# A change to a kernel

A Trainium2 kernel in raw Bass. Each change is traced through the code before it is run; then its result is given, and at the end why.

## The inputs

From the reference program:

~~~python
kernel_name = 'mk_xattn_ffn_d2_seqx_r4_3f2755'
~~~

The reference program's inputs, by name, type and shape:

~~~text
x: float32 [16, 128, 512]
ctx_2048: float32 [16, 128, 512]
L0_xattn_w_in: float32 [384, 128]
L0_xattn_b_in: float32 [384]
L0_xattn_w_out: float32 [128, 128]
L0_xattn_b_out: float32 [128]
L0_xattn_w_ct: float32 [128, 128]
L0_xattn_b_ct: float32 [128]
L0_ffn_weight1: bfloat16 [1408, 512]
L0_ffn_weight2: bfloat16 [1408, 512]
L0_ffn_weight3: bfloat16 [512, 1408]
L1_xattn_wq: float32 [512, 512]
L1_xattn_bq: float32 [512]
L1_xattn_wkv: float32 [1024, 512]
L1_xattn_bkv: float32 [1024]
L1_xattn_wp: float32 [512, 512]
L1_xattn_bp: float32 [512]
L1_ffn_gate_w: float32 [32, 512]
L1_ffn_bias: float32 [32]
L1_ffn_w_gate: float32 [32, 256, 512]
L1_ffn_w_up: float32 [32, 256, 512]
L1_ffn_w_down: float32 [32, 512, 256]
L1_ffn_sg: float32 [256, 512]
L1_ffn_su: float32 [256, 512]
L1_ffn_sd: float32 [512, 256]
~~~

## The kernel

This version passes the check below. Parts that the changes do not touch are left out, as marked.

~~~python
import math
from contextlib import ExitStack
import concourse.bass as bass
from concourse import mybir
ALU = mybir.AluOpType
ACT = mybir.ActivationFunctionType
AX = mybir.AxisListType
F32 = mybir.dt.float32
F16 = mybir.dt.float16
BF16 = mybir.dt.bfloat16
U32 = mybir.dt.uint32
P = 128
NB, S, D = 16, 128, 512
# ... lines 14 to 16 left out
BAND = 64
WIN = P + 2 * BAND
QT = D // P
# ... lines 20 to 49 left out
def phase_layer0_attention(nc, T, I):
# ... lines 51 to 58 left out
    ident, identb = T["ident"], T["identb"]
# ... lines 60 to 67 left out
    mask = sb("band_mask", [P, 2, WIN], BF16)
# ... lines 69 to 77 left out
    va = sb("v_ones", [P, 2, QT, H0, 2 * D0], F32)
    mx = sb("row_max", [P, 2, 4 * QT], F32)
    mparts = sb("max_parts", [16, 2, P], BF16)
    pt = sb("probs_t", [P, 8, 2, WIN], F32)
    oc = sb("o_cols", [P, D], F32)
    rs = sb("o_recip", [P, 16], F32)
    on = sb("o_rows", [P, QT, H0 * D0], F32)
# ... lines 85 to 91 left out
    sca = sb("sc_blocks", [SBP, 3, 2, BLK], BF16)
    scf = sb("sc_work", [SBP, 3, 2, BLK], F32)
    sums = sb("sc_sums", [P, 3], F32)
    mean = sb("sc_mean", [P, 3], BF16)
    am = sb("sc_am", [SBP, 3, 2], F32)
    qf = sb("sc_qf", [SBP, 3, 2], BF16)
    rqf = sb("sc_rqf", [SBP, 3, 2], F32)
    scb = sb("sc_bf", [SBP, 3, 2, BLK], BF16)
    lvl = sb("nf4_scaled", [P, 2, CH], BF16)
    above = sb("nf4_above", [P, 2, NLV, CH], F16)
    ident16 = sb("ident_f16", [P, P], F16)
    half16 = sb("nf4_half_step", [P, NLV - NDV, P], F16)
    cut = sb("nf4_sign_at", [P, NLV - NDV], F32)
    nmr = sb("neg_mean_rstd", [P, NB, 1], F32)
    rsum = sb("row_sum", [P, NB, 1], F32)
    negmean = sb("neg_mean", [P, NB, 1], F32)
    sqsum = sb("square_sum", [P, NB, 1], F32)
    unread = sb("unread", [P, 2, D], BF16)
    fold = sb("nf4_fold", [P, MBLK // P // 2, BLK], BF16)
    masked = sb("masked_scores", [P, 2, 2, WIN], BF16)
    ones = T["ones"]
    M = [ctx.enter_context(nc.psum_tensor(f"ps_max{k}", [P, 2, WIN], F32)) for k in range(2)]
    SP = [ctx.enter_context(nc.psum_tensor(f"ps_sc{k}", [P, 2, WIN], F32)) for k in range(2)]
    O = ctx.enter_context(nc.psum_tensor("ps_o", [P, D], F32))
    NF = ctx.enter_context(nc.psum_tensor("ps_nf4", [P, CH], F32))
    G = [ctx.enter_context(nc.psum_tensor(f"ps_g{k}", [P, D], F32)) for k in range(2)]
    dr_parts = [nc.dram_tensor(f"dr_parts{k}", [2, 2, 3, P // 2, D], BF16).ap() for k in range(2)]
    dr_max = nc.dram_tensor("dr_max", [4, 2, 16, P], BF16).ap()
    dr_sc = nc.dram_tensor("dr_sc", [3, MBLK], BF16).ap()
    dr_rep = nc.dram_tensor("dr_rep", [3, MBLK], BF16).ap()
    s_w, s_wo, s_wn = dma_sem("a_weights"), dma_sem("a_weights_out"), [dma_sem(f"a_nf4_in{m}") for m in range(3)]
    s_x = [dma_sem(f"a_xin{k}") for k in range(len(X_AT) - 1)]
    s_scw, s_scr, s_repw, s_repr = (dma_sem(n) for n in ("a_sc_wr", "a_sc_rd", "a_rep_wr", "a_rep_rd"))
    s_pw = [[dma_sem(f"a_parts_wr{k}{g}") for g in range(2)] for k in range(2)]
    s_ld = [dma_sem("a_stack_g0"), dma_sem("a_stack_g1")]
    s_mw, s_mw0, s_mr0 = dma_sem("a_max_wr"), dma_sem("a_first_max_wr"), dma_sem("a_first_max_rd")
    s_mr = [dma_sem("a_max_rd0"), dma_sem("a_max_rd1")]
    s_ctx = [dma_sem("a_ctx0"), dma_sem("a_ctx1")]
    s_c, s_cx, s_ko, s_sc = sem("a_const"), sem("a_const_pool"), sem("a_k_ones"), sem("a_sc")
    s_st, s_mv, s_std, s_rstd = sem("a_bn"), sem("a_mv"), sem("a_std"), sem("a_rstd")
    s_sum, s_nf = sem("a_sc_sum"), sem("a_nf4")
    s_abs, s_fold, s_am = sem("a_nf4_magnitudes"), sem("a_nf4_fold"), sem("a_block_max")
    s_rs1, s_rs2 = sem("a_row_sum"), sem("a_square_sum")
    s_sg, s_cut, s_nmr = sem("a_nf4_sign"), sem("a_nf4_sign_at"), sem("a_neg_mean_rstd")
    s_i16, s_lv, s_ab, s_lm, s_nw = sem("a_ident_f16"), sem("a_nf4_scaled"), sem("a_nf4_above"), sem("a_nf4_mm"), sem("a_nf4_done")
    s_xn, s_proj, s_p1, s_res, s_p2, s_p3 = (sem(n) for n in
        ("a_xn", "a_proj", "a_part1", "a_resid", "a_part2", "a_part3"))
    s_vp, s_v = sem("a_v_proj"), sem("a_v")
    s_smax, s_mx, s_mT, s_mp = sem("a_smax"), sem("a_max"), sem("a_max_t"), sem("a_max_parts")
    s_s, s_e, s_pv = sem("a_scores"), sem("a_exp"), sem("a_pv")
    s_in, s_pad = sem("a_probs_in_band"), sem("a_probs_pad")
# ... lines 143 to 148 stand in the diff
    def batches(e, body):
        for b in range(2):
            body(0, b, b, b == 0, False, False)
        with nc.Fori(1, NB // 2 - 1, engines=[e.engine], hint_back_edge=True) as j:
            for b in range(2):
                body(j, 2 * j + b, b, False, False, False)
        for b in range(2):
            body(NB // 2 - 1, NB - 2 + b, b, False, True, b == 1)
    def kept(kp):
        return (BAND, 2 * WIN) if kp == 0 else (0, 2 * WIN - BAND)
    def chunk_cols(qt):
        lo, hi = max(0, qt * P - BAND), min(D, qt * P + P + BAND)
        return lo, hi, lo - (qt * P - BAND)
    blocks = [(0, 8), (1, 8), (2, 22)]
    PRODUCTS = [(qst, 0, [(0, 0, 2), (2, 0, 3), (5, 0, 1)]), (kst, 1, [(0, 0, 3), (3, 0, 1), (4, 0, 2)])]
    NF_INC = 4
    MEAN_AT = D - 4
    NSG = NLV - NDV
    nb = CH // BLK
    blocked = lambda t: t.rearrange("p (n k) -> p n k", k=BLK)
    columns = lambda m: blocked(wn[:, bass.ds(m * CH, CH)])
    of_block = lambda t, m: t[:, bass.ds(m * nb, nb)].rearrange("p (n o) -> p n o", o=1).broadcast_to((P, nb, BLK))
    SIGN_AT = [[[8], [9, 10], [], [], [], [11], [12], [13, 14]], [[8], [9], [10], [], [11], [12], [13], [14]]]
    MCOL = MBLK * BLK // P
    MNB = MBLK // P
    PIECES = [(m, lo, lo + MNB // 2, fold[:]) for m in (1, 2) for lo in (0, MNB // 2)]
    def load_x(e, k):
        lo, hi = X_AT[k:k + 2]
        e.dma_start(x[:, lo:hi, :], I["x"][lo:hi].rearrange("b s d -> s b d")).then_inc(s_x[k], 16)
    with nc.Block() as block:
        @block.sync
        def _(sp):
            load_x(sp, 0)
            sp.dma_start(w_in[:], I["w_in_t"].rearrange("e (c o) -> e c o", c=3)).then_inc(s_w, 16)
            sp.dma_start(bias[:, 0:3], I["b_in"]).then_inc(s_w, 16)
            sp.dma_start(bv_row[:], row(I["b_in_row"][2 * P:3 * P])).then_inc(s_w, 16)
            load_x(sp, 1)
            sp.dma_start(bias[:, 3:4], I["b_out"]).then_inc(s_wo, 16)
            sp.dma_start(bias[:, 4:5], I["b_ct"]).then_inc(s_wo, 16)
            sp.dma_start(w_out[:], I["w_out_t"]).then_inc(s_wo, 16)
            sp.dma_start(w_ct[:], I["w_ct"]).then_inc(s_wo, 16)
            def write_parts(i, b):
                sp.wait_ge(s_p1, 2 * i + 2)
                sp.wait_ge(s_p2, 2 * i + 2)
                sp.wait_ge(s_p3, 2 * i + 2)
                for g in range(2):
                    sp.dma_start(dr_parts[b][g].rearrange("a c r t -> r (a c) t"), parts[64 * g:64 * g + 64].rearrange("p a c t -> p (a c) t")).then_inc(s_pw[b][g], 16)
            def load_stack(i, b, g, n):
                sp.wait_ge(s_pw[b][g], n)
                for stack, src, slots in PRODUCTS:
# ... lines 199 to 201 left out
            def max_out(b, g, u):
                sp.wait_ge(s_mp, 2 * u + 2)
                sp.dma_start(dr_max[2 * b + g].rearrange("c a t -> a c t"), mparts[:]).then_inc(s_mw, 16)
# ... lines 205 to 212 left out
            def body(j, i, b, first, last, final):
# ... lines 214 to 219 left out
                if not final:
# ... lines 221 to 224 left out
                if not final:
# ... lines 226 to 231 left out
        def _(pool):
            for m in (ident, identb):
# ... lines 234 to 236 left out
            for m in (ident, identb):
                pool.affine_select(out=m[:], in_=m[:], compare_op=ALU.not_equal, fill=1.0, base=0,
                                   pattern=[[-1, P]], channel_multiplier=1).then_inc(s_cx, 1)
            pool.affine_select(out=mask[:], in_=mask[:], compare_op=ALU.is_ge, fill=NEG, base=0,
                               pattern=[[0, 2], [1, WIN]], channel_multiplier=-1).then_inc(s_cx, 1)
            pool.wait_ge(s_cx, 6)
            pool.affine_select(out=mask[:], in_=mask[:], compare_op=ALU.is_ge, fill=NEG, base=2 * BAND,
                               pattern=[[0, 2], [-1, WIN]], channel_multiplier=1).then_inc(s_cx, 1)
# ... lines 245 to 271 left out
            pool.wait_ge(s_mp, 2)
            pool.dma_start(dr_max[0].rearrange("c a t -> a c t"), mparts[:]).then_inc(s_mw0, 16)
# ... lines 274 to 278 left out
            def band(u, c):
                pool.wait_ge(s_e, 8 * u + c + 1)
                pool.nop(nofuse=True)
                low, high = pt[:, c, :, 0:P], pt[:, c, :, P:WIN]
# ... lines 283 to 286 left out
            def body(j, i, b, first, last, final):
# ... lines 288 to 292 left out
                for c in range(8):
                    band(2 * i + 1, c)
                    if c == 4 and isinstance(i, int) and i == 1:
# ... lines 296 to 301 left out
            pool.memset(pt[:, 0:4, 0, 0:BAND], 0.0).then_inc(s_pad, 1)
            pool.wait_ge(s_pad, 1)
            pool.memset(pt[:, 4:8, 1, WIN - BAND:WIN], 0.0).then_inc(s_pad, 1)
# ... lines 305 to 307 left out
        def _(act):
# ... lines 309 to 315 left out
            def first_part(i, b, k):
                act.wait_ge(s_proj, 2 * i + 1 + k)
                if k == 0 and (not isinstance(i, int) or i > 0):
                    for g in range(2):
                        act.wait_ge(s_pw[1 - b][g], (8 * (i - b) + 16) if b else 8 * i)
                act.activation(parts[:, k, 0, :], G[k][:], ACT.Identity, bias=bias[:, k:k + 1]).then_inc(s_p1, 1)
# ... lines 322 to 342 left out
            def ot_copy(i):
                act.wait_ge(s_ob, i + 1)
                ge(act, s_op, i)
                act.activation(ot[:], G[1][:], ACT.Copy).then_inc(s_otc, 1)
            def relu(i):
                act.wait_ge(s_op, i + 1)
                ge(act, s_y, i)
                act.activation(ro[:], G[0][:], ACT.Relu, bias=bias[:, 3:4]).then_inc(s_ro, 1)
# ... lines 351 to 387 left out
            def body(j, i, b, first, last, final):
                if isinstance(i, int) and i == 1:
# ... lines 390 to 394 left out
                    for k in SIGN_AT[0][c]:
                        nf4_sign(2 * i, 0, k)
                    if c == 2 and not first:
                        o_copy(2 * i - 1, 1)
                    if c in (2, 6) and first:
                        magnitudes(0 if c == 2 else 1)
                    if c in (2, 3) and not last:
                        first_part(i + 2, b, c - 2)
                    if c in (4, 5) and not last:
                        second_part(i + 2, c - 4)
                for c in range(8):
                    exps(2 * i + 1, c)
                    for k in SIGN_AT[1][c]:
                        nf4_sign(2 * i + 1, 1, k)
                    if c in (2, 6) and first:
                        magnitudes(2 if c == 2 else 3)
                    if c == 1 and not first:
                        ot_copy(i - 1)
                    if c == 3:
                        o_copy(2 * i, 0)
                    if c == 4 and not first:
                        relu(i - 1)
            batches(act, body)
            o_copy(2 * NB - 1, 1)
            for k in range(NDV, NLV - 2):
                nf4_sign(NCH - 1, 0, k)
            ot_copy(NB - 1)
            for k in range(NLV - 2, NLV):
                nf4_sign(NCH - 1, 0, k)
            relu(NB - 1)
        @block.tensor
        def _(pe):
            pe.wait_ge(s_w, 16 * 3)
            pe.wait_ge(s_cx, 7)
            pe.wait_ge(s_c, 3)
            def proj(i, b, k):
                if k == 0:
                    pe.wait_ge(s_xn, i + 1)
                pe.matmul(G[k][:], w_in[:, k, :], xn[:, b, :], start=True, stop=True).then_inc(s_proj, 1)
            def proj_v(i, b):
                for t in range(QT):
                    mm = pe.matmul(G[0][:, t * P:(t + 1) * P], xn[:, b, t * P:(t + 1) * P], w_in[:, 2, :], start=True, stop=True)
                mm.then_inc(s_vp, 1)
            def smax(u, b, g, c):
                hp, qt = c // QT, c % QT
                lo, hi, off = chunk_cols(qt)
                m = M[c % 2]
                ge(pe, s_mx, 8 * u + c - 1)
                for k in range(2):
                    h = 4 * g + 2 * hp + k
# ... lines 445 to 453 stand in the diff
                ge(pe, s_e, 8 * u + c - 1)
                s = SP[c % 2]
                for k in range(2):
                    kt = 2 * kp + k
                    lo, hi, off = chunk_cols(kt)
                    mm = pe.matmul(s[:, k, off:off + hi - lo], kst[0:98, b, h, kt * P:(kt + 1) * P],
                                   qst[0:98, b, h, lo:hi], start=True, stop=True)
                mm.then_inc(s_s, 1)
            def pv(u, b, g, kp):
                pe.wait_ge(s_in, 8 * u + 4 * kp + 4)
                if kp == 0:
                    ge(pe, s_oc, u)
                for k in range(2):
                    kt = 2 * kp + k
                    lo, hi, off = chunk_cols(kt)
                    for j in range(4):
                        mm = pe.matmul(O[32 * j:32 * j + 32, lo:hi], va[:, b, kt, 4 * g + j, :],
                                       pt[:, 4 * kp + j, k, off:off + hi - lo],
                                       start=(kt == 0), stop=(kt == QT - 1), skip_group_check=True)
                mm.then_inc(s_pv, 1)
            def o_turn(u):
                pe.wait_ge(s_oc, u + 1)
                for t in range(QT):
                    mm = pe.transpose(G[0][:, t * P:(t + 1) * P], oc[:, t * P:(t + 1) * P], ident[:])
                mm.then_inc(s_oT, 1)
            def o_back(i):
                pe.wait_ge(s_on, 2 * i + 2)
                for t in range(QT):
                    mm = pe.transpose(G[1][:, t * P:(t + 1) * P], on[:, t, :], ident[:])
                mm.then_inc(s_ob, 1)
            def out_proj(i):
                pe.wait_ge(s_otc, i + 1)
                pe.wait_ge(s_on, 2 * i + 2)
                pe.matmul(G[0][:], w_out[:], ot[:], start=True, stop=True).then_inc(s_op, 1)
            def ct(i):
                pe.wait_ge(s_y, i + 1)
                pe.matmul(G[1][:], w_ct[:], yy[:], start=True, stop=True).then_inc(s_ct, 1)
            def nf4_sum(m, g, ks):
                pe.wait_ge(s_ab, NF_INC * m + NF_INC)
                if ks[0] == 0:
                    ge(pe, s_nw, m)
                if NDV in ks:
                    pe.wait_ge(s_sg, NSG * m + NSG)
                for k in ks:
                    mm = pe.matmul(NF[:], ident16[:] if k < NDV else half16[:, k - NDV, :], above[:, g, k, :], start=(k == 0), stop=(k == NLV - 1), skip_group_check=True)
                if ks[-1] == NLV - 1:
                    mm.then_inc(s_lm, 1)
            NF_KS = list(range(NLV))
            NF_AT = [[], [0, 1], [2, 3], [4, 5], [6, 7, 8], [9, 10], [11, 12], [13, 14]]
            def nf4_mean(lo, hi):
                pe.wait_ge(s_sum, 2 * min(lo, 1) + 1)
                pe.matmul(G[0][:, MEAN_AT + lo:MEAN_AT + hi], ones[0:SBP, :], sums[0:SBP, lo:hi], start=True, stop=True).then_inc(s_sum, 1)
            for i in range(2):
                if i == 1:
                    pe.wait_ge(s_v, 1)
                    pe.wait_ge(s_p1, 2)
                    pe.wait_ge(s_res, 2)
                for k in range(2):
                    proj(i, i, k)
                if i == 0:
                    pe.wait_ge(s_p1, 1)
                    pe.wait_ge(s_res, 1)
                    proj_v(0, 0)
            for g in range(2):
                if g == 0:
                    pe.wait_ge(s_res, 4)
                    pe.wait_ge(s_p1, 4)
                pe.wait_ge(s_ld[g], 96)
# ... lines 522 to 528 stand in the diff
                for c in range(8):
# ... lines 530 to 536 stand in the diff
                            pe.wait_ge(s_mr0, 16)
# ... lines 538 to 547 stand in the diff
                        nf4_sum(2 * i - 1, 1, NF_AT[c])
                    if c == 1 and not last:
                        if not first:
                            pe.wait_ge(s_on, 2 * i - 1)
                        else:
# ... lines 553 to 559 stand in the diff
                            pe.wait_ge(s_p1, 2 * i + 5)
                            pe.wait_ge(s_res, 2 * i + 5)
                        else:
                            pe.wait_ge(s_on, 2 * i - 1)
                        proj_v(i + 1, 1 - b)
                    if c == 5:
                        pv(2 * i, b, 0, 0)
                    if c == 6 and not first:
                        if not final:
                            pe.wait_ge(s_v, i + 2)
                        else:
                            pe.wait_ge(s_on, 2 * i - 1)
                        o_turn(2 * i - 1)
                for c in range(8):
                    if c == 0:
# ... lines 575 to 580 stand in the diff
                    scores(2 * i + 1, b, 1, c)
                    if c == 1:
                        if not last:
# ... lines 584 to 606 stand in the diff
                    if c == 5:
                        pv(2 * i + 1, b, 1, 0)
                    if c == 6:
                        if first:
# ... lines 611 to 618 stand in the diff
                        ct(i - 1)
            pe.wait_ge(s_i16, 1 + NSG)
            pe.wait_ge(s_ko, 1)
            pe.wait_ge(s_wo, 16 * 4)
            batches(pe, body)
            i = NB - 1
            pv(2 * i + 1, 1, 1, 1)
            pe.wait_ge(s_on, 2 * i + 1)
            o_turn(2 * i + 1)
            nf4_sum(NCH - 2, 1, NF_KS)
            pe.wait_ge(s_x1, i)
            o_back(i)
            out_proj(i)
            nf4_sum(NCH - 1, 0, NF_KS)
            ct(i)
        @block.vector
        def _(dve):
            dve.memset(T["eps"][:], EPS).then_inc(s_c, 1)
            dve.memset(ones[:], 1.0).then_inc(s_c, 1)
            dve.memset(va[:], 1.0).then_inc(s_c, 1)
            def row_stats(lo, hi):
                for b in range(lo, hi):
                    dve.wait_ge(s_x[[k for k in range(len(X_AT) - 1) if X_AT[k] <= b][-1]], 16)
                    layer_norm_stats(dve, x, b, stats, mv, s_st, s_mv)
            def row_scale(k, lo, hi):
                dve.wait_ge(s_std, k + 2)
                dve.reciprocal(rstd[:, lo:hi], std[:, lo:hi]).then_inc(s_rstd, 1)
                dve.wait_ge(s_rstd, k + 1)
                mean = mv[:, lo:hi, 0:1] if k < 2 else negmean[:, lo:hi]
                dve.scalar_tensor_tensor(out=nmr[:, lo:hi], in0=mean, scalar=-1.0 if k < 2 else 1.0, in1=rstd[:, lo:hi],
                                         op0=ALU.mult, op1=ALU.mult).then_inc(s_nmr, 1)
            row_stats(0, 2)
            row_scale(0, 0, 2)
            def norm_x(i, b):
                ge(dve, s_proj, 2 * i - 2)
                ge(dve, s_vp, i - 1)
                dve.tensor_scalar(xn[:, b, :], x[:, i, :], mv[:, i, 0:1], rstd[:, i, :],
                                  ALU.subtract, ALU.mult).then_inc(s_xn, 1)
            def resid_part(i, k):
                dve.wait_ge(s_p1, 2 * i + k + 1)
                ge(dve, s_p3, 2 * i + k - 1)
                dve.scalar_tensor_tensor(out=resid[:, k, :], in0=G[k][:], scalar=bias[:, k:k + 1],
                                         in1=parts[:, k, 0, :], op0=ALU.add, op1=ALU.subtract).then_inc(s_res, 1)
            def third_part(i, k):
                dve.wait_ge(s_p2, 2 * i + k + 1)
                dve.tensor_tensor(parts[:, k, 2, :], resid[:, k, :], parts[:, k, 1, :], ALU.subtract).then_inc(s_p3, 1)
            def gated(i, b):
                dve.wait_ge(s_ro, i + 1)
                dve.wait_ge(s_ctx[b], 8 * (i - b) + 16)
                ge(dve, s_ct, i)
                dve.tensor_tensor(yy[:], ro[:], ctx_sb[:, b, :], ALU.mult).then_inc(s_y, 1)
            def v_copy(i, b):
                dve.wait_ge(s_vp, i + 1)
                ge(dve, s_pv, 4 * i - 4)
                dve.tensor_tensor(va[:, b, :, :, 0:D0], G[0][:].rearrange("p (t h d) -> p t h d", t=QT, d=D0),
                                  bv_row[:].rearrange("p (o h d) -> p o h d", o=1, d=D0).broadcast_to((P, QT, H0, D0)),
                                  ALU.add).then_inc(s_v, 1)
            def take_max(u, g, c):
                hp, qt = c // QT, c % QT
                lo, hi, off = chunk_cols(qt)
                dve.wait_ge(s_smax, 8 * u + c + 1)
                if c == 0:
                    ge(dve, s_mT, u - 1)
                ge(dve, s_mx, 8 * u + c - 1)
                dve.nop(nofuse=True)
                for k in range(2):
                    at = 8 * hp + QT * k + qt
# ... lines 686 to 701 stand in the diff
                o4 = G[0][:].rearrange("p (a w) -> p a w", w=2 * D0)
                dve.wait_ge(s_oT, u + 1)
                ge(dve, s_on, u)
                dve.reciprocal(rs[:].rearrange("p (a o) -> p a o", o=1), o4[:, :, D0:D0 + 1]).then_inc(s_rs, 1)
                dve.wait_ge(s_rs, u + 1)
                if g == 0:
                    ge(dve, s_ob, i)
                dve.tensor_tensor(on[:, :, 64 * g:64 * g + 64].rearrange("p t (h d) -> p t h d", d=D0),
                                  o4[:, :, 0:D0].rearrange("p (t h) d -> p t h d", t=QT),
                                  rs[:].rearrange("p (t h o) -> p t h o", t=QT, o=1).broadcast_to((P, QT, 4, D0)),
                                  ALU.mult).then_inc(s_on, 1)
            def add_x(i):
                dve.wait_ge(s_ct, i + 1)
                dve.scalar_tensor_tensor(out=x[:, i, :], in0=G[1][:], scalar=bias[:, 4:5], in1=x[:, i, :],
                                         op0=ALU.add, op1=ALU.add).then_inc(s_x1, 1)
            norm_x(0, 0)
            norm_x(1, 1)
            row_stats(2, 4)
            dve.wait_ge(s_cx, 7)
            dve.tensor_copy(ident16[:], ident[:]).then_inc(s_i16, 1)
            for k in range(NDV, NLV):
                dve.tensor_scalar(half16[:, k - NDV, :], ident[:], (LEVELS[k + 1] - LEVELS[k]) / 2, None, ALU.mult).then_inc(s_i16, 1)
                dve.memset(cut[:, k - NDV:k - NDV + 1], -between(STEPS[k])).then_inc(s_cut, 1)
            resid_part(0, 0)
            resid_part(0, 1)
            third_part(0, 0)
            third_part(0, 1)
            v_copy(0, 0)
            def block_max(j):
                m, lo, hi, buf = PIECES[j]
                dve.wait_ge(s_abs, j + 1)
                for t, k in enumerate((BLK // 2, BLK // 4, BLK // 8)):
                    dve.tensor_tensor(buf[:, :, 0:k], buf[:, :, 0:k], buf[:, :, k:2 * k], ALU.max).then_inc(s_fold, 1)
                    dve.wait_ge(s_fold, 3 * j + t + 1)
                dve.tensor_reduce(sc1[:, m * MNB + lo:m * MNB + hi], buf[:, :, 0:BLK // 8], AX.X, ALU.max).then_inc(s_am, 1)
            n = [0]
            def chain(op):
                n[0] += 1
                op.then_inc(s_nf, 1)
                dve.wait_ge(s_nf, n[0])
            def block_recip(lo, hi):
                at = slice(lo * MNB, hi * MNB)
                dve.wait_ge(s_am, 1 if lo == 0 else 5)
                chain(dve.tensor_scalar(rsc1[:, at], sc1[:, at], TINY, None, ALU.max))
                chain(dve.reciprocal(rsc1[:, at], rsc1[:, at]))
            def block_sums(lo, hi):
                dve.wait_ge(s_scr, 16 if lo == 0 else 32)
                dve.tensor_reduce(sums[0:SBP, lo:hi], sca[:, lo:hi].rearrange("p m s k -> p m (s k)"), AX.X, ALU.add).then_inc(s_sum, 1)
            def block_mean(lo, hi):
                dve.wait_ge(s_sum, 2 * min(lo, 1) + 2)
                chain(dve.tensor_scalar(mean[:, lo:hi], G[0][:, MEAN_AT + lo:MEAN_AT + hi], 1.0 / MBLK, None, ALU.mult))
            def block_scales(lo, hi):
                k = hi - lo
                a, f, c, q, rq, t = scb[:, lo:hi], scf[:, lo:hi], sca[:, lo:hi], qf[:, lo:hi], rqf[:, lo:hi], am[:, lo:hi]
                mean_of = mean[0:SBP, lo:hi].rearrange("p (m a b) -> p m a b", a=1, b=1).broadcast_to((SBP, k, 2, BLK))
                bc = lambda v: v.rearrange("p m (s o) -> p m s o", o=1).broadcast_to((SBP, k, 2, BLK))
                chain(dve.tensor_tensor(a, c, mean_of, ALU.subtract))
                chain(dve.tensor_reduce(t, a, AX.X, ALU.max, apply_absolute_value=True))
                chain(dve.reciprocal(t, t))
                chain(dve.tensor_scalar(q, t, 128.0, None, ALU.mult))
                chain(dve.reciprocal(rq, q))
                chain(dve.tensor_tensor(a, a, bc(q), ALU.mult))
                chain(dve.tensor_scalar(f, a, RND, None, ALU.add))
                chain(dve.tensor_scalar(f, f, -RND, 127.0, ALU.add, ALU.min))
                chain(dve.tensor_scalar(f, f, -128.0, None, ALU.max))
                chain(dve.tensor_tensor(a, f, bc(rq), ALU.mult))
                dve.tensor_tensor(a, a, mean_of, ALU.add).then_inc(s_sc, 1)
            dve.wait_ge(s_wn[0], 16)
            dve.tensor_reduce(sc1[:, 0:MNB], blocked(wn[:, 0:MCOL]), AX.X, ALU.max, apply_absolute_value=True).then_inc(s_am, 1)
            resid_part(1, 0)
            resid_part(1, 1)
            third_part(1, 0)
# ... lines 774 to 780 stand in the diff
            block_sums(0, 1)
            block_recip(0, 1)
            def nf4_scale(m, g):
                ge(dve, s_ab, NF_INC * (m - 1))
                ge(dve, s_sg, NSG * (m - 1))
                dve.scalar_tensor_tensor(out=blocked(lvl[:, g, :]), in0=columns(m), scalar=-TINY, in1=of_block(rsc1, m),
                                         op0=ALU.add, op1=ALU.mult).then_inc(s_lv, 1)
            def nf4_compare(m, g, c):
                if c == 0:
                    dve.wait_ge(s_lv, m + 1)
                    ge(dve, s_lm, m - 1)
                if c < 4:
                    for k in range(2 * c, 2 * c + 2):
                        op = dve.tensor_scalar(above[:, g, k, :], lvl[:, g, :], STEPS[k], LEVELS[k + 1] - LEVELS[k], ALU.is_gt, ALU.mult)
                    op.then_inc(s_ab, 1)
            def nf4_weight(m):
                dve.wait_ge(s_lm, m + 1)
                dve.wait_ge(s_repr, 16 if isinstance(m, int) and m < 2 else 48)
                dve.scalar_tensor_tensor(out=columns(m), in0=blocked(NF[:]), scalar=SIGN_BASE, in1=of_block(rep, m),
                                         op0=ALU.add, op1=ALU.mult).then_inc(s_nw, 1)
            nf4_scale(0, 0)
            block_mean(0, 1)
            def body(j, i, b, first, last, final):
                second = isinstance(i, int) and i == 1
# ... lines 805 to 812 stand in the diff
                        v_copy(i + 1, 1 - b)
                    if c in (3, 7) and first:
                        block_max(0 if c == 3 else 1)
                    if c == 5 and first:
                        block_scales(0, 1)
                    if c == 5 and second:
                        block_sums(1, 3)
                        block_recip(1, 3)
                    if c in (6, 7) and not last:
                        third_part(i + 2, c - 6)
                    if c == 7 and not first:
                        o_norm(i - 1, 1)
                    if c == 0:
                        if not first:
                            nf4_weight(2 * i - 2)
                    nf4_compare(2 * i, 0, c)
                    if c == 2:
                        nf4_scale(2 * i + 1, 1)
# ... lines 831 to 838 stand in the diff
                        block_scales(1, 3)
                    if c in (3, 7) and first:
                        block_max(2 if c == 3 else 3)
                    if c == 6 and not first:
                        gated(i - 1, 1 - b)
                    if c == 7:
                        o_norm(i, 0)
                    if c == 0:
                        if not first:
                            nf4_weight(2 * i - 1)
                    nf4_compare(2 * i + 1, 1, c)
                    if c == 2:
                        nf4_scale(2 * i + 2, 0)
                if first:
                    row_scale(2, DVE_ROWS, NB)
                if not first:
                    add_x(i - 1)
            batches(dve, body)
            nf4_weight(NCH - 3)
            o_norm(NB - 1, 1)
            for c in range(8):
                nf4_compare(NCH - 1, 0, c)
            nf4_weight(NCH - 2)
            def next_stats(lo, hi):
                for b in range(lo, hi):
                    dve.bn_stats(T["stats"][:, b, :], x[:, b, :]).then_inc(s_st, 1)
            next_stats(0, 2)
            gated(NB - 1, 1)
            next_stats(2, 4)
            nf4_weight(NCH - 1)
            add_x(NB - 1)
            dve.tensor_reduce(T["wmax"][:], rep[:, 0:2 * MBLK // P].rearrange("p (m k) -> p m k", m=2), AX.X, ALU.max,
                              apply_absolute_value=True).then_inc(s_nw, 1)
    ctx.close()
def layer_norm_stats(dve, x, b, stats, mv, s_st, s_mv):
    dve.bn_stats(stats[:, b, :], x[:, b, :]).then_inc(s_st, 1)
    dve.wait_ge(s_st, b + 1)
    dve.bn_aggr(mv[:, b, :], stats[:, b, :]).then_inc(s_mv, 1)
def attention_weights(nc, ctx, nat):
    sb = lambda n, s, d: ctx.enter_context(nc.sbuf_tensor(n, s, d))
    sem = lambda n: ctx.enter_context(nc.semaphore(n))
    return {
        "bank": ctx.enter_context(nc.psum_tensor("c_r0", [P, D], F32)),
        "nat": nat,
        "int": sb("c_wint", [P, 2, KT, D], BF16),
        "absmax": sb("c_wam", [P, 2, KT], F32),
        "scale": sb("c_wscale", [P, 2, KT], F32),
        "recip": sb("c_wrecip", [P, 2, KT], F32),
        "diag": sb("c_diag", [P, KT, P], F32),
        "kv": sb("c_wkv", [P, KT, 2 * D], F32),
        "bqk": sb("c_bqk", [P, 2 * KT], F32),
# ... lines 890 to 918 left out
def round_attention_weights(dve, W, ident, part):
# ... lines 920 to 938 left out
    elif part == 7:
        for t in range(KT):
            op = dve.tensor_scalar(W["diag"][:, t, :], ident[:], W["scale"][:, 1, t:t + 1], None, ALU.mult)
# ... lines 942 to 944 left out
def phase_layer0_ffn(nc, T, I, W):
# ... lines 946 to 951 left out
    x, wn, ident, identb, ones = T["x"], T["wn"], T["ident"], T["identb"], T["ones"]
# ... lines 953 to 975 left out
    PS = [W["bank"] if k == 5 else T["gate_banks"][k - 6] if k > 5 else ctx.enter_context(nc.psum_tensor(f"f_ps{k}", [P, 512], F32)) for k in range(8)]
# ... lines 977 to 985 left out
    def ge(e, s, val):
        if not isinstance(val, int) or val > 0:
            e.wait_ge(s, val)
# ... lines 989 to 1023 left out
    with nc.Block() as block:
# ... lines 1025 to 1030 left out
        def _(pool):
            pool.tensor_copy(ident16[:], ident[:]).then_inc(s_i16, 1)
# ... lines 1033 to 1038 left out
        def _(pe):
# ... lines 1040 to 1046 left out
            pe.transpose(PS[7][0:2, 0:P], T["wmax"][:], ident[:]).then_inc(s_wmm, 1)
# ... lines 1048 to 1120 left out
        def _(act):
# ... lines 1122 to 1126 left out
            turned = 0
            for p, (what, n, _, _) in enumerate(order):
                if what != "x":
                    turned += 1
                if p == 0:
                    root(0)
                if what == "wa":
                    act.wait_ge(s_wT, turned)
# ... lines 1135 to 1162 left out
        def _(dve):
# ... lines 1164 to 1181 left out
            def split_rows(gi, t):
                i = GT * gi + t
                if not (isinstance(gi, int) and i < 2):
# ... lines 1185 to 1196 left out
            dve.tensor_scalar(wmd[:], ident[0:2, 0:2], wm[:, 0:1], None, ALU.mult).then_inc(s_wm, 1)
# ... lines 1198 to 1211 left out
            turned = 0
            for p, (what, n, _, _) in enumerate(order):
                if what != "x":
                    turned += 1
                if what == "wd":
                    dve.wait_ge(s_wT, turned)
# ... lines 1218 to 1229 left out
            def body(g, last):
                for ft in range(FT):
                    tile(g * FT + ft, ft, ft % 2)
                    if last:
# ... lines 1234 to 1241 left out
                        if 1 <= ft <= WEIGHT_PARTS:
                            round_attention_weights(dve, W, ident, ft - 1)
# ... lines 1244 to 1263 left out
def phase_layer1_attention(nc, T, I, W):
    ctx = ExitStack()
    sb = lambda n, s, d: ctx.enter_context(nc.sbuf_tensor(n, s, d))
    sem = lambda n: ctx.enter_context(nc.semaphore(n))
    x, ident, identb, ones = T["x"], T["ident"], T["identb"], T["ones"]
# ... lines 1269 to 1313 left out
    R = [W["bank"]] + [ctx.enter_context(nc.psum_tensor(f"c_r{k}", [P, D], F32)) for k in range(1, 3)]
# ... lines 1315 to 1318 left out
    s_q, s_qs, s_qb, s_kc, s_v, s_vc = (sem(n) for n in
        ("c_q_mm", "c_q_scale", "c_q_bias", "c_k_copy", "c_v_mm", "c_v_copy"))
    s_S, s_nm, s_ex, s_T, s_pc, s_pv = (sem(n) for n in ("c_scores", "c_max", "c_exp", "c_p_turn", "c_p_copy", "c_pv"))
    s_oc, s_on, s_rs, s_om, s_och, s_oq = (sem(n) for n in ("c_o_copy", "c_o_turn", "c_o_rs", "c_o_norm", "c_o_step", "c_oq_done"))
# ... lines 1323 to 1326 left out
    def ge(e, s, val):
        if not isinstance(val, int) or val > 0:
            e.wait_ge(s, val)
# ... lines 1330 to 1344 left out
    with nc.Block() as block:
        @block.sync
        def _(sp):
            def load(g, par):
                ge(sp, s_k, 4 * g - 4)
                ge(sp, s_v, 2 * g - 2)
# ... lines 1351 to 1384 left out
        def _(pe):
# ... lines 1386 to 1405 left out
            def v_proj(g, par, bb, half):
# ... lines 1407 to 1414 left out
                if half == 1:
                    mm.then_inc(s_v, 1)
# ... lines 1417 to 1465 left out
            def turn(n, k):
                pe.wait_ge(s_ex, n + 1)
                ge(pe, s_pc, n - 1)
                for j in range(4):
                    mm = pe.transpose(TB[k % 2][:, j * P:(j + 1) * P], pr[:, k % 2, j, :], ident[:])
# ... lines 1471 to 1476 left out
            def o_turn(i):
                pe.wait_ge(s_oc, i + 1)
                ge(pe, s_os, i)
                for t in range(KT):
                    mm = pe.transpose(R[2][:, t * P:(t + 1) * P], oc[:, t * P:(t + 1) * P], ident[:])
                mm.then_inc(s_on, 1)
# ... lines 1483 to 1496 left out
            def next_turn(m):
# ... lines 1498 to 1502 left out
                for t in range(KT):
                    mm = pe.transpose(R[m % 2][:, t * P:(t + 1) * P], next_rows(m, m + 1)[:, t * P:(t + 1) * P], ident[:])
# ... lines 1505 to 1572 left out
        def _(act):
# ... lines 1574 to 1608 left out
            def piece(g, par, k):
# ... lines 1610 to 1615 left out
                elif k == 4:
                    xq_copy(g, 1)
                    sx_copy(g)
                    if isinstance(g, int) and g == 0:
# ... lines 1620 to 1624 left out
            def o_copy(i):
                act.wait_ge(s_pv, 4 * i + 4)
                ge(act, s_on, i)
# ... lines 1628 to 1644 left out
            def body(g, par, first, last):
                for bb in range(GB):
                    i = 2 * g + bb
                    start = first and bb == 0
                    for ot in range(KT):
# ... lines 1650 to 1668 left out
                        if isinstance(g, int) and g == NG - 2 and bb == 1 and ot == 3:
# ... lines 1670 to 1679 left out
        def _(dve):
            QS = 5
            def row_scale(g, bb):
# ... lines 1683 to 1693 left out
                dve.tensor_scalar(sxd[:, bb, :], ident[:], am[:, 1:2], None, ALU.mult)
# ... lines 1695 to 1701 left out
            def v_copy(g, par, bb):
                dve.wait_ge(s_v, 2 * g + bb + 1)
# ... lines 1704 to 1737 left out
            def o_norm(i, bb):
                c0 = OS * i
                dve.wait_ge(s_on, i + 1)
# ... lines 1741 to 1790 left out
            def body(g, par, first, last):
                for bb in range(GB):
                    i = 2 * g + bb
                    start = first and bb == 0
                    for ot in range(KT):
# ... lines 1796 to 1811 left out
                        if isinstance(g, int) and g == NG - 2 and bb == 1 and ot == 2:
# ... lines 1813 to 1833 left out
def phase_layer1_moe(nc, T, I, out):
    ctx = ExitStack()
    sb = lambda n, s, d: ctx.enter_context(nc.sbuf_tensor(n, s, d))
    sem = lambda n: ctx.enter_context(nc.semaphore(n))
    x, ident, ones = T["x"], T["ident"], T["ones"]
# ... lines 1839 to 1861 left out
    def ge(e, s, val):
        if not isinstance(val, int) or val > 0:
            e.wait_ge(s, val)
# ... lines 1865 to 1941 left out
    def old(e):
        return not isinstance(e, int) or e >= 2
    with nc.Block() as block:
        @block.gpsimd
        def _(pool):
# ... lines 1947 to 1966 left out
            def gather(e, buf, q):
                here = isinstance(e, int) and e < 4
# ... lines 1969 to 2049 left out
        def _(pe):
# ... lines 2051 to 2060 left out
            def lists_turn(q):
                pe.wait_ge(s_lc, q + 1)
                ge(pe, s_lr, q)
                pe.transpose(LTB[:, 0, :], lsb[:, 0:S0], ident[:])
                for k in range(2):
                    mm = pe.matmul(LTB[S1 * k:S1 * k + S1, 1, :], lsb[:, S0:CAP], ident[:], start=True, stop=True, skip_group_check=True)
# ... lines 2067 to 2074 left out
            def last_turn(b):
                pe.wait_ge(s_h, b - HL + 1)
                ge(pe, s_tc, b - HL - 1)
                for t in range(KT):
                    mm = pe.transpose(YB[b % 2][:, t * P:(t + 1) * P], h[:, b, t * P:(t + 1) * P], ident[:])
# ... lines 2080 to 2087 left out
            def logits_turn():
                pe.wait_ge(s_lgc, 1)
                for c in range(4):
                    mm = pe.transpose(LT[:, c * P:(c + 1) * P], lgt[:, c * P:(c + 1) * P], ident[:])
# ... lines 2092 to 2115 left out
            def turn(e, par, buf, q):
# ... lines 2117 to 2119 left out
                if isinstance(e, int) and e == 0:
# ... lines 2121 to 2124 left out
                for t in range(KT):
                    mm = pe.transpose(XB[t // 2][:, t % 2, 0:S0], xg[:, buf, t * P:(t + 1) * P], ident[:])
                    if buf % 2 == 0:
                        mm = pe.transpose(XB[t // 2][:, t % 2, S0:2 * P], xgp[:, buf // 2, t * P:(t + 1) * P], ident[:])
# ... lines 2129 to 2147 left out
            def down(e, par):
                pe.wait_ge(s_wd[par], 8 * (e - par) + 16)
                pe.wait_ge(s_it, e + 1)
                for a in range(2):
                    if isinstance(e, int) and e == 0:
# ... lines 2153 to 2280 left out
        def _(dve):
# ... lines 2282 to 2302 left out
            def onehots(q, half, tiles):
                if tiles[0] == 0 and not (isinstance(q, int) and q == 0):
# ... lines 2305 to 2440 left out
def build(nc, I, out):
    with ExitStack() as ctx:
        sb = lambda n, s, d: ctx.enter_context(nc.sbuf_tensor(n, s, d))
        T = {
            "ctx": ctx,
            "x": sb("x_sb", [P, NB, D], F32),
            "ident": sb("ident", [P, P], F32),
# ... lines 2448 to 2455 left out
        with nc.sbuf_tensor("nf4_w", [P, WCOL], BF16) as wn, ExitStack() as kept, ExitStack() as ahead:
# ... lines 2457 to 2513 left out
    I = {k[3:]: nc.dram_tensor(k, v.shape, mybir.dt.from_np(v.dtype), kind="ExternalInput").ap() for k, v in arrays.items()}
# ... lines 2515 to 2518 left out
~~~

## The check

Each version is built for the chip and then run in the instruction-level simulator with its race detector on. The run must end, and the outputs must be finite and agree with the reference within bounds. A version can fail by a data race, a semaphore race, a deadlock, NaN or inf, wrong values, a read of memory that it has not written, or a refusal by the build. The simulator fills memory that was never written with NaN and refuses most reads of bytes that still belong to an earlier tile.

## Change 1, to the kernel above

~~~diff
--- before.py
+++ after.py
@@ -143,6 +143,7 @@
     s_oc, s_oT, s_rs, s_on = sem("a_o_copy"), sem("a_o_turn"), sem("a_o_recip"), sem("a_o_norm")
     s_ob, s_otc, s_op, s_ro = sem("a_o_back"), sem("a_ot_copy"), sem("a_out"), sem("a_relu")
     s_y, s_ct, s_x1 = sem("a_gated"), sem("a_ct"), sem("a_x1")
+    FIRST_MT, MT, MT_AT = G[0][0:16, 0:P], M[1][0:16, :, WIN - BAND:WIN], QT - 1
     def ge(e, s, v):
         if not isinstance(v, int) or v > 0:
             e.wait_ge(s, v)
@@ -445,9 +446,9 @@
                     mm = pe.matmul(m[:, k, off:off + hi - lo], qst[0:96, b, h, qt * P:qt * P + P],
                                    kst[0:96, b, h, lo:hi], start=True, stop=True)
                 mm.then_inc(s_smax, 1)
-            def max_t(u, g):
+            def max_t(u, g, out):
                 pe.wait_ge(s_mx, 8 * u + 8)
-                pe.transpose(G[g][0:16, 0:P], mx[:, g, :], ident[:]).then_inc(s_mT, 1)
+                pe.transpose(out, mx[:, g, :], ident[:]).then_inc(s_mT, 1)
             def scores(u, b, g, c):
                 kp, j = c // 4, c % 4
                 h = 4 * g + j
@@ -522,7 +523,7 @@
                 for c in range(8):
                     smax(g, 0, g, c)
                 if g == 0:
-                    max_t(0, 0)
+                    max_t(0, 0, FIRST_MT)
             pe.wait_ge(s_mp, 2)
             nf4_mean(0, 1)
             def body(j, i, b, first, last, final):
@@ -530,7 +531,13 @@
                     if c == 0:
                         if not final:
                             pe.wait_ge(s_ld[0], 96 * (i + 2))
+                    if c == MT_AT:
+                        if not final:
+                            pe.wait_ge(s_mx, 8 * (2 * i + 2) + c - 1)
+                        max_t(2 * i + 1, 1, MT)
                     if not final:
+                        if c == MT_AT + 2:
+                            pe.wait_ge(s_mp, 4 * i + 4)
                         smax(2 * i + 2, 1 - b, 0, c)
                     if c == 0:
                         if first:
@@ -538,10 +545,6 @@
                         else:
                             pe.wait_ge(s_mr[0], 16 * i)
                     scores(2 * i, b, 0, c)
-                    if c == 0:
-                        pe.wait_ge(s_mp, 4 * i + 2)
-                        ge(pe, s_x1, i - 1)
-                        max_t(2 * i + 1, 1)
                     if c == 1 and not first:
                         pv(2 * i - 1, 1 - b, 1, 1)
                     if c and not first:
@@ -553,7 +556,7 @@
                             pe.wait_ge(s_nf, 3)
                         proj(i + 2, b, 0)
                     if c == 2 and not last:
-                        pe.wait_ge(s_mp, 4 * i + 4)
+                        ge(pe, s_x1, i - 1)
                         proj(i + 2, b, 1)
                     if c == 4 and not final:
                         if not last:
@@ -575,6 +578,11 @@
                         if not final:
                             pe.wait_ge(s_ld[1], 96 * (i + 2))
                     if not final:
+                        if c == MT_AT:
+                            pe.wait_ge(s_mx, 8 * (2 * i + 3) + c - 1)
+                            max_t(2 * i + 2, 0, MT)
+                        if c == MT_AT + 2:
+                            pe.wait_ge(s_mp, 4 * i + 6)
                         smax(2 * i + 3, 1 - b, 1, c)
                     if c == 0:
                         pe.wait_ge(s_mr[1], 16 * i + 16)
@@ -584,23 +592,16 @@
                             pe.wait_ge(s_p1, 2 * i + 6)
                             pe.wait_ge(s_res, 2 * i + 6)
                         else:
-                            pe.wait_ge(s_mp, 4 * i + 4)
-                        if not final:
-                            if first:
-                                pe.wait_ge(s_v, 2)
-                            else:
-                                pe.wait_ge(s_on, 2 * i)
-                            if isinstance(i, int) and i == 1:
-                                nf4_mean(1, 3)
-                            max_t(2 * i + 2, 0)
+                            pe.wait_ge(s_x1, i - 1)
+                        if isinstance(i, int) and i == 1:
+                            pe.wait_ge(s_on, 2 * i)
+                            nf4_mean(1, 3)
                         pv(2 * i, b, 0, 1)
                         if not first:
                             o_back(i - 1)
                     if c:
                         nf4_sum(2 * i, 0, NF_AT[c])
                     if c == 3 and not first:
-                        if not final:
-                            pe.wait_ge(s_mp, 4 * i + 6)
                         if isinstance(i, int) and i == 1:
                             pe.wait_ge(s_nf, 16)
                         out_proj(i - 1)
@@ -611,8 +612,6 @@
                             pe.wait_ge(s_v, 2)
                         else:
                             pe.wait_ge(s_ro, i)
-                        if first:
-                            pe.wait_ge(s_mp, 4 * i + 6)
                         o_turn(2 * i)
                     if c == 7 and not first:
                         pe.wait_ge(s_otc, i)
@@ -686,16 +685,16 @@
                     op = dve.tensor_tensor_reduce(masked[:, c % 2, k, off:off + hi - lo], M[c % 2][:, k, off:off + hi - lo], mask[:, k, off:off + hi - lo],
                                                   1.0, -3e38, ALU.add, ALU.max, mx[:, g, at:at + 1])
                 op.then_inc(s_mx, 1)
-            def max_parts(u, g):
-                mt = G[g][0:16, 0:P]
+            def max_parts(u, mt):
+                turned = lambda t: t.rearrange("p (a w) -> p a w", w=BAND)
                 dve.wait_ge(s_mT, u + 1)
                 if isinstance(u, int) and u == 1:
                     dve.wait_ge(s_mw0, 16)
                 else:
                     ge(dve, s_mw, 16 * (u - 1))
-                dve.tensor_scalar(mparts[:, 0, :], mt, -1.0, None, ALU.mult).then_inc(s_mp, 1)
+                dve.tensor_scalar(turned(mparts[:, 0, :]), mt, -1.0, None, ALU.mult).then_inc(s_mp, 1)
                 dve.wait_ge(s_mp, 2 * u + 1)
-                dve.scalar_tensor_tensor(out=mparts[:, 1, :], in0=mt, scalar=-1.0, in1=mparts[:, 0, :],
+                dve.scalar_tensor_tensor(out=turned(mparts[:, 1, :]), in0=mt, scalar=-1.0, in1=turned(mparts[:, 0, :]),
                                          op0=ALU.mult, op1=ALU.subtract).then_inc(s_mp, 1)
             def o_norm(i, g):
                 u = 2 * i + g
@@ -774,7 +773,7 @@
             third_part(1, 1)
             for c in range(8):
                 take_max(0, 0, c)
-            max_parts(0, 0)
+            max_parts(0, FIRST_MT.rearrange("p (a w) -> p a w", w=BAND))
             for c in range(8):
                 take_max(1, 1, c)
             row_scale(1, 2, DVE_ROWS)
@@ -805,8 +804,8 @@
                 for c in range(8):
                     if not final:
                         take_max(2 * i + 2, 0, c)
-                    if c == 1:
-                        max_parts(2 * i + 1, 1)
+                    if c == MT_AT:
+                        max_parts(2 * i + 1, MT)
                     if c in (3, 4) and not last:
                         resid_part(i + 2, c - 3)
                     if c == 5 and not final:
@@ -831,8 +830,8 @@
                 for c in range(8):
                     if not final:
                         take_max(2 * i + 3, 1, c)
-                    if c == 2 and not final:
-                        max_parts(2 * i + 2, 0)
+                        if c == MT_AT:
+                            max_parts(2 * i + 2, MT)
                     if c == 2 and second:
                         block_mean(1, 3)
                     if c == 3 and second:
~~~

### Trace

1. Hunks in order.
- Names: `FIRST_MT` = `G[0][0:16, 0:P]`, `MT` = `M[1][0:16, :, 192:256]` (WIN = 128+128 = 256), `MT_AT` = 3.
- `max_t` takes its PSUM target.
- Prologue: unit 0 uses `FIRST_MT`, as before.
- PE first loop: `max_t(2i+1)` moves from c=0 into `G[1]` to c=3 into `MT`, with an `s_mx` wait; c=5 gains an `s_mp` wait.
- `proj(i+2,b,1)` swaps its `s_mp` wait for `s_x1`.
- PE second loop: `max_t(2i+2)` moves from c=1 into `G[0]` to c=3 into `MT`; several `s_mp`, `s_v` and `s_on` waits go.
- DVE: `max_parts` takes the tile, uses [16,2,64] views, and moves to c=3 in both loops.

2. Do the columns of `MT` collide with the score chunk issued beside it? Chunk c=3 has qt=3: lo = 320, hi = min(512,576) = 512, off = 320-320 = 0, so `smax` writes columns 0:192 of each k half of `M[1]`. `MT` is 192:256 in both halves, so the columns are disjoint. M[1] is 2·256·4 = 2 KiB, one bank. The `start=True` of `smax` comes after the transpose and clears bits over the whole bank. The Trainium skill's PSUM page states that it clears bits and not data, and nothing later accumulates onto `MT`. The k=1 matmul already does the same to k=0's data, which `take_max` reads afterwards.

3. Can the transpose overwrite M[1] while DVE still reads chunk 1? Chunk c=1 (qt=1: lo 64, off 0, width 256) fills columns 0:256, so it covers `MT`. The new wait is `pe.wait_ge(s_mx, 8 * (2 * i + 2) + c - 1)` = 8u+2 for u=2i+2, which means chunks 0 and 1 are read. For i=0 it is 18. The second loop has 8(2i+3)+2, 26 at i=0. In the final trip the wait is absent, but `max_t(31)` waits for `s_mx` 8·31+8 = 256, after the last read of M[1]. The bank is idle then.

4. Does a later write destroy `MT` before `max_parts` has read it? The next M[1] writer is c=5. It waits for `s_mp` 4i+4; `max_parts(2i+1)` ends at 2(2i+1)+2 = 4i+4. In the second loop the wait is 4i+6 and `max_parts(2i+2)` ends at 2(2i+2)+2 = 4i+6. Both DVE reads precede the second increment, as DVE itself waits at 2u+1 between them.

5. Could DVE read M[1] while PE writes chunk 3 into the same bank, a PSUM collision? DVE issues `take_max(...,3)` before `max_parts`, and that waits for `s_smax` 8u+4, the completion of chunk 3. Chunk 4 goes to M[0]. In the final trip no `smax` exists and `s_mT` orders the read. No overlap remains.

6. Is `mx` reused safely although the transpose is later? `take_max(2i+3,1,0)` waits for `s_mT` 2i+2, which is `max_t(2i+1)`. `take_max(2i+4,0,0)` waits for 2i+3, which is `max_t(2i+2)`. Transposes stay in unit order 0,1,2,..., so counts agree.

7. G[1] without the maxima: is `proj(i+2,b,1)` ordered after its last reader? Its predecessor is `ct(i-2)`, issued in body i-1 and read by `add_x(i-2)`, which makes `s_x1` i-1. `ge(pe, s_x1, i - 1)` matches. i=0: earlier `proj(1,1,1)` was drained by `s_p1` 4 and `s_res` 4. i=1: body 0's second loop waited for `s_p1` 6 and `s_res` 6. i=2: `s_x1` 1, `add_x(0)`.
`o_back(i-1)` at second c=1 follows `s_p1` and `s_res` 2i+6 when a projection ran. In bodies 14 and 15 it follows `s_x1` 13 and 14, which are `add_x(12)` and `add_x(13)`. `ct(i-1)` follows `s_otc` i. Each writer has its wait.

8. G[0] with the removed waits. Body 0: `FIRST_MT` is read by `s_mp` 2, waited for before `nf4_mean(0,1)`; `proj(2,b,0)` waits for `s_nf` 3 after the mean is read. `proj_v` waits for `s_p1` and `s_res` 2i+5. `o_turn(0)` waits for `s_v` 2, so `v_copy(1)` has read.
Body 1: proj after `s_on` 1; `o_turn(1)` after `s_v` 3; `nf4_mean(1,3)` after `s_on` 2 = 2i, kept explicitly; `out_proj(0)` after `s_nf` 16 (2+1+10+2+1 chains) and its own `s_on` 2; `o_turn(2)` after `s_ro` 1.
Middle trips: `out_proj(i-1)` itself waits for `s_on` 2i, covering `o_norm(i-1,1)`. Last: `o_turn(29)` in body 15 waits for `s_on` 29. The deleted `s_mp` waits guarded only the transposes that left G[0].

9. Did a deleted `s_v` wait carry `va` for `pv`? `pv(0)` needs `s_v` 1, taken in the prologue (`pe.wait_ge(s_v, 1)`). `pv(2)` needs 2, taken at second c=6 of body 0. Later bodies take `s_v` i+2 at first c=6, before body i+1. Covered.

10. Deadlock. PE at c=3 needs chunk 1 read, and `take_max(…,1)` sits earlier in the DVE order. PE at c=5 needs `max_parts`, which DVE reaches after chunk 3; PE issued that before c=5. `max_parts` needs `s_mT`, issued before chunk 3. Between, PE c=4 needs `s_res` 2i+5 from `resid_part(i+2,0)`, placed at DVE c=3 right after `max_parts`; nothing there waits for PE c=4.
`scores(2i+1)` needs `s_mr[1]` at second c=0, after `max_parts(2i+1)` in the first loop; `scores(2i+2)` needs `s_mr[0]` one body later.
Body 1's second loop: `block_mean(1,3)` at DVE c=2 needs `nf4_mean` at PE c=1, whose `s_sum` 3 and `s_on` 2 come from DVE's first loop.
The order of the sync queue's body is left out. `max_parts(2i+1)` formerly already followed chunk 1 of unit 2i+2 and so already needed the same `s_ld[0]`; the added chunks need no new load.

11. `s_mw` guards: u=1 uses `s_mw0`, u=2 needs 16 from `max_out(1)`, u=2i+1 needs 16·2i. Unchanged, and reached later than before. Delayed `s_mp` only strengthens waits in unseen code.

12. Operand legality. Transpose input [128,16] gives 16 rows of 128 values; the output view [16,2,64] holds 128 in order a,w, so `turned` restores column order in `mparts`. Dim 0 steps rows and later dims stay in the partition. It is fp32 within one bank. DVE takes one PSUM input per instruction, the other being bf16 SBUF; all shapes are [16,2,64], and `FIRST_MT` is rearranged likewise. Whether the builder insists on a two-dimensional transpose output is not something the Trainium skill says; no printed line shows such a check.

13. Weighing: no race, cycle or wrong index came out of the traces. The riskiest new access is `max_parts` reading `MT` in M[1] beside the score chunks; it is closed by `take_max(...,3)`, which comes first and waits for `s_smax` 8u+4, and by `pe.wait_ge(s_mp, 4 * i + 4)` (and 4i+6) before chunk 5, with the `s_mx` wait before the transpose. The residue of doubt is the three-dimensional transpose output and the unprinted sync order. The forecast is a pass.

Verdict before the run: it passes the check (chance of passing: 85 in 100).

### Result

The version passed the check. It also gave the right result on a Trainium2 chip.

## Why change 1 passed

A near version failed with a data race:

~~~text
PsumBankConflict: PSUM bank conflict (core 0): DVE READ(ps_max1) and the earlier PE WRITE(ps_max1) both use PSUM bank 1, partitions 0-31, and nothing orders them: the earlier instruction is PE instruction #59 and engine DVE is only synchronized with PE instructions through #57.
Prior Instruction I-1756 :  PE Matmult out=[dt.float32@ps_max1_set+256:[[512, 128], [1, 192]]] in=[dt.bfloat16@k_stack_set+4928:[[8192, 96], [1, 192]], dt.bfloat16@q_stack_set+4992:[[8192, 96], [1, 128]]] start_tensor_calc=True stop_tensor_calc=True tile_size=(128, 128) tile_position=(0, 0)  update:S[a_smax]++1
[cut]
~~~

From that version to this one:

~~~diff
--- before.py
+++ after.py
@@ -803,8 +803,8 @@
                 second = isinstance(i, int) and i == 1
                 for c in range(8):
+                    if not final:
+                        take_max(2 * i + 2, 0, c)
                     if c == MT_AT:
                         max_parts(2 * i + 1, MT)
-                    if not final:
-                        take_max(2 * i + 2, 0, c)
                     if c in (3, 4) and not last:
                         resid_part(i + 2, c - 3)
@@ -830,7 +830,7 @@
                 for c in range(8):
                     if not final:
+                        take_max(2 * i + 3, 1, c)
                         if c == MT_AT:
                             max_parts(2 * i + 2, MT)
-                        take_max(2 * i + 3, 1, c)
                     if c == 2 and second:
                         block_mean(1, 3)
~~~

The transposed maxima now sit in columns 192:256 of both halves of `M[1]`, the same PSUM bank that `smax` chunk 3 is filling. The bytes are disjoint, but the PSUM page's rule is that two engines must be kept apart by bank and quadrant, not by address. So DVE may read `MT` only once chunk 3's matmuls are complete.

PE issues `max_t` before `smax(..., 3)`. Waiting on `s_mT` alone therefore covers the transpose and leaves the chunk's matmuls free to run. What orders them is that DVE runs `take_max(..., 3)` first, and it holds `dve.wait_ge(s_smax, 8 * u + c + 1)`. On the other side, PE's next writer of `M[1]`, chunk 5, waits for `s_mp` 4i+4 or 4i+6.

The near version had `max_parts` ahead of `take_max` at c = 3. Its message names a DVE read of `ps_max1` against a PE matmul writing `[1, 192]` at `ps_max1_set+256`, which is the k=1 half of chunk 3, carrying `a_smax`. It is PE instruction #59, while DVE was synchronized only through #57. Swapping the two calls puts the `s_smax` wait before the read in both loops.

The trace in hindsight. Step 5 decided it: `take_max(...,3)` comes first and waits for `s_smax` 8u+4, exactly the order that the near version lacked. Steps 3 and 4 close the other sides: `s_mx` 18 and 26 at i=0, and `s_mp` 4i+4 and 4i+6. Recounting `s_nf` gives 2+1+10+2+1 = 16, as step 8 has it. No step's conclusion is false, but step 8's last sentence holds for `G[0]` alone: the two deleted 4i+4 waits guarded the transpose that left `G[1]`, which step 7 covers. Step 10 leaned on the unprinted sync body, and step 12 left open the three-dimensional transpose output; the pass settles both for the build and the simulator, and the chip run gave the right result.

To carry over. When a small result is parked in unused columns of a PSUM bank that another engine is still filling, check that its reader waits for the neighbouring write too, since disjoint columns of one bank and quadrant still collide.
